# A change to a kernel

A Trainium2 kernel in raw Bass. Each change is traced through the code before it is run; then its result is given, and at the end why.

## The inputs

From the reference program:

~~~python
kernel_name = 'mk_seq_preln_d4_jaxref_r8_4e0b3b'
~~~

The reference program's inputs, by name, type and shape:

~~~text
L0_attn_x: float32 [16, 512, 128]
L0_attn_qkv_w: float32 [128, 384]
L0_attn_qkv_b: float32 [384]
L0_attn_out_w: float32 [128, 128]
L0_attn_out_b: float32 [128]
L0_attn_norm1_w: float32 [128]
L0_attn_norm2_w: float32 [128]
L0_attn_mlp_w1: float32 [128, 512]
L0_attn_mlp_b1: float32 [512]
L0_attn_mlp_w2: float32 [512, 128]
L0_attn_mlp_b2: float32 [128]
L0_ffn_W_r: float32 [128, 128]
L0_ffn_W_k: float32 [128, 128]
L0_ffn_W_v: float32 [128, 128]
L0_ffn_mu_r: float32 [128]
L0_ffn_mu_k: float32 [128]
L1_attn_Wq: float32 [128, 16, 64]
L1_attn_Wkv_down: float32 [128, 32]
L1_attn_Wk_up: float32 [32, 16, 64]
L1_attn_Wv_up: float32 [32, 16, 64]
L1_attn_Wout: float32 [16, 64, 128]
L1_ffn_router_w0: float32 [128, 32]
L1_ffn_wg0: float32 [32, 128, 64]
L1_ffn_wu0: float32 [32, 128, 64]
L1_ffn_wd0: float32 [32, 64, 128]
L1_ffn_router_w1: float32 [128, 32]
L1_ffn_wg1: float32 [32, 128, 64]
L1_ffn_wu1: float32 [32, 128, 64]
L1_ffn_wd1: float32 [32, 64, 128]
L2_attn_Wq: float32 [128, 128]
L2_attn_bq: float32 [128]
L2_attn_Wk: float32 [128, 128]
L2_attn_bk: float32 [128]
L2_attn_Wv: float32 [128, 128]
L2_attn_bv: float32 [128]
L2_attn_Wo: float32 [128, 128]
L2_attn_bo: float32 [128]
L2_ffn_router_w: float32 [8, 128]
L2_ffn_expert_weights: float32 [8, 128, 128]
L3_attn_norm_w: float32 [128]
L3_attn_in_proj_w: float32 [772, 128]
L3_attn_conv_w: float32 [512, 4]
L3_attn_conv_b: float32 [512]
L3_attn_dt_bias: float32 [4]
L3_attn_A_log: float32 [4]
L3_attn_D_param: float32 [4]
L3_attn_gate_w: float32 [256]
L3_attn_out_proj_w: float32 [128, 256]
L3_ffn_gamma1: float32 [128]
L3_ffn_Wq: float32 [128, 128]
L3_ffn_bq: float32 [128]
L3_ffn_Wdown: float32 [128, 64]
L3_ffn_bdown: float32 [64]
L3_ffn_Wup: float32 [64, 256]
L3_ffn_bup: float32 [256]
L3_ffn_Wo: float32 [128, 128]
L3_ffn_bo: float32 [128]
L3_ffn_gamma2: float32 [128]
L3_ffn_Wg: float32 [128, 8]
L3_ffn_bg: float32 [8]
L3_ffn_We: float32 [8, 128, 128]
~~~

## The kernel

This version passes the check below. Parts that the changes do not touch are left out, as marked.

~~~python
from contextlib import ExitStack
import numpy as np
import concourse.bass as bass
from concourse import mybir
ALU = mybir.AluOpType
ACT = mybir.ActivationFunctionType
AX = mybir.AxisListType.X
F32 = mybir.dt.float32
BF16 = mybir.dt.bfloat16
U32 = mybir.dt.uint32
I32 = mybir.dt.int32
SEQS, T, D = 16, 512, 128
TAPS = 4
PAD = TAPS - 1
# ... lines 15 to 38 left out
def program(nc, dram, x_in, out, sorted_x, sorted_y, kept_x, routes, returns, starts):
    with ExitStack() as ctx:
# ... lines 41 to 56 left out
        F = pair_sb("f", [P, PAD + T])
# ... lines 58 to 74 left out
        def cut(q, at, *shape):
            n = int(np.prod(shape))
            assert at + n <= 7168
            v = arena[q][:, at:at + n]
            names = " ".join("abc"[:len(shape)])
            kw = {k: s for k, s in zip("abc", shape)}
            return v.rearrange(f"p ({names}) -> p {names}", **kw) if len(shape) > 1 else v
        twin = [ctx.enter_context(nc.psum_tensor(f"twin{i}", [P, 2, 512], F32)) for i in range(4)]
        bank = [twin[i // 2][:, i % 2] for i in range(8)]
        def pb(q, b):
            return bank[4 * q + b]
        def pb3(q, b, n=4):
            return bank[4 * q + b].rearrange("p (t d) -> p t d", t=n)
# ... lines 88 to 95 left out
                if len(self) == len(pool_of_signals):
                    pool_of_signals.append(ctx.enter_context(nc.semaphore(f"signal{len(self)}")))
                self[name] = pool_of_signals[len(self)]
                return self[name]
        setup = {name: ctx.enter_context(nc.semaphore(name)) for name in ("weights_loaded", "absorbed", "exp_a", "zeros",
                                                                          "fronts_clear")}
        loaded_first = [name for name in dram if name not in EXPERTS_ONLY]
        with nc.Block() as block:
            @block.sync
            def _(sp):
                for name in loaded_first:
                    sp.dma_start(W[name], dram[name]).then_inc(setup["weights_loaded"], 16)
                sp.wait_ge(setup["weights_loaded"], 16 * len(loaded_first))
            @block.gpsimd
            def _(pool):
                pool.memset(minus_half[:], -0.5)
                pool.memset(zeros[:], 0.0).then_inc(setup["zeros"], 1)
                for q in PAIR:
                    pool.memset(normed[q], 0.0)
                for q in PAIR:
                    pool.memset(VA[q][:], 1.0)
                    pool.memset(F[q][:], 0.0)
            @block.tensor
            def _(pe):
                pe.wait_ge(setup["weights_loaded"], 16 * len(loaded_first))
                for h in range(H):
                    o, c = HD1 * (h % 2), h // 2
                    last = pe.matmul(bank[h % 2][:, (h // 2) * LAT:(h // 2 + 1) * LAT], W["l1_wq_t"][o:o + HD1, c],
                                     W["l1_wk_t"][o:o + HD1, c], start=True, stop=True)
                for h in range(H):
                    o, c, g, j = HD1 * (h % 2), h // 2, h // HG, h % HG
                    last = pe.matmul(bank[2 + h % 2][LAT * j:LAT * (j + 1), g * P:(g + 1) * P],
                                     W["l1_wv_t"][o:o + HD1, c], W["l1_wout"][o:o + HD1, c],
                                     start=True, stop=True)
                last.then_inc(setup["absorbed"], 1)
            @block.vector
            def _(dve):
                dve.wait_ge(setup["absorbed"], 1)
                aq = absorbed_q[:].rearrange("p g (k two c) -> p two (g k) c", k=2, two=2)
                for par in range(2):
                    dve.tensor_copy(aq[:, par], bank[par][:, 0:8 * LAT].rearrange("p (h c) -> p h c", c=LAT))
                for j in range(HG):
                    of_head = slice(LAT * j, LAT * (j + 1))
                    dve.tensor_copy(absorbed_o[of_head], bank[2 + j % 2][of_head].rearrange("p (g d) -> p g d", g=HG))
                dve.tensor_scalar(one_minus_mu[:], W["l0f_mu"], -1.0, 1.0, ALU.mult, ALU.add)
                dve.tensor_tensor(taps_in[:], W["l3_cw"], W["l3_win"][:, DI:DI + 4 * P].unsqueeze(1).broadcast_to(
                    [P, TAPS, 4 * P]), ALU.mult)
                dve.wait_ge(setup["exp_a"], 1)
                dve.tensor_scalar(neg_a[:], neg_a[:], -1.0, None, ALU.mult)
            @block.scalar
            def _(act):
                act.wait_ge(setup["weights_loaded"], 16 * len(loaded_first))
                act.activation(neg_a[:], W["l3_alog"], ACT.Exp).then_inc(setup["exp_a"], 1)
                act.wait_ge(setup["zeros"], 1)
                for rows in sorted_x:
                    fronts = rows[0:NE1 * REGION].rearrange("(e r) d -> e r d", r=REGION)[:, 0:BLOCK]
                    act.dma_start(fronts.rearrange("e (p i) d -> p e (i d)", i=2),
                                  zeros[:].unsqueeze(1).broadcast_to([P, NE1, 2 * D])
                                  ).then_inc(setup["fronts_clear"], 16)
        l0_k4 = [cut(q, 0, HG, T) for q in PAIR]
        l0_q4 = [cut(q, 2048, HG, T) for q in PAIR]
        l0_kcs = [cut(q, 4096, NT, 2, P) for q in PAIR]
        l0_qcs = [cut(q, 5120, 2, T) for q in PAIR]
        l0_st = [cut(q, 6144, (NT - 1) * 2 * (H * (DH + 1) + 24)).rearrange("p (c s d) -> p c s d", c=NT - 1, s=2)
                 for q in PAIR]
        l0_spare = [got[q][:].rearrange("p n d -> p (n d)") for q in PAIR]
        l0_q = [l0_spare[q][:, 1536:2048] for q in PAIR]
        l0_pt = [ring[:, 2 * n:2 * n + 2] for n in range(3)] + [
            l0_spare[q][:, 512:1536].rearrange("p (e t) -> p e t", e=2) for q in PAIR]
        l0_inv = [HR[n][:].rearrange("p t d -> p (t d)") for n in range(2)]
        l0_tmp = [HR[q][:].rearrange("p t d -> p (t d)")[:, 0:2 * H * (DH + 1)].rearrange("p (s c) -> p s c", s=2)
                  for q in PAIR]
        l0_y = [[B[q][:].rearrange("p t d -> p (t d)"), cut(q, 4096, T), cut(q, 4608, T), l0_q[q]] for q in PAIR]
        VAT = [VA[q][:, 0:NT * H * (DH + 1)].rearrange("p (t h c) -> p t h c", t=NT, h=H) for q in PAIR]
        l0_gelu = [cut(q, 0, 4, T) for q in PAIR]
        at_q = [cut(q, 0, HG, T) for q in PAIR]
        at_lat = [cut(q, 2048, T) for q in PAIR]
        at_lv = [cut(q, 2560, NT, LAT) for q in PAIR]
        at_rows = [cut(1, 5760 + 256 * n, 256).bitcast(BF16) for n in range(2)]
        at_split = [cut(n, 6272, 256).bitcast(BF16).rearrange("p (i j r) -> p i j r", i=NT, j=HG) for n in range(2)]
# ... lines 176 to 182 stand in the diff
        at_kq = [(B[q][:].rearrange("p t d -> p (t d)"), HR[q][:].rearrange("p t d -> p (t d)")) for q in PAIR]
        at_pt["l2"] = ([cut(q, 4768, 2, T) for q in PAIR] + [ring[:, 2 * n:2 * n + 2] for n in range(3)])
        at_shift = [cut(q, 5792, NT, HG, LAT) for q in PAIR]
        at_y = [[t[q][:].rearrange("p t d -> p (t d)") for t in (A, B, HR)] + [cut(q, 6656, T)] for q in PAIR]
        mo_lg = [cut(q, 0, 8, NE1) for q in PAIR]
        mo_ex = [cut(q, 256, 8, NE1) for q in PAIR]
        mo_m8 = [cut(q, 512, 8, 8) for q in PAIR]
        mo_i8 = [cut(q, 576, 8, 8) for q in PAIR]
        mo_if = [cut(q, 640, 8, 8) for q in PAIR]
        mo_w = [cut(q, 704, 4, 8) for q in PAIR]
        mo_c = [cut(q, 736, 8, NE1) for q in PAIR]
        mo_t = [cut(q, 992, 8, NE1) for q in PAIR]
        mo_c3 = [cut(q, 1248, 8 * 48) for q in PAIR]
        mo_ct = [cut(q, 1632, 512) for q in PAIR]
        mo_ones = [cut(q, 1248, 128).bitcast(BF16).rearrange("p (t c) -> p t c", t=NT) for q in PAIR]
        mo_rank = [cut(q, 1632, NT, GROUPS * NE1) for q in PAIR]
        mo_fb = [cut(q, 2656, 2, T) for q in PAIR]
        ma_xc = [cut(q, 0, 4, T) for q in PAIR]
        ma_xt = [cut(q, 2048, NT, DI) for q in PAIR]
        ma_bt = [cut(q, 3072, NT, P) for q in PAIR]
        ma_xd = [cut(q, 3584, NT, DI) for q in PAIR]
        ma_z = [cut(q, 4608, NT, DI) for q in PAIR]
        ma_y = [cut(q, 5632, NT, DI) for q in PAIR]
        ma_sm = [cut(q, 6656, 16, 16) for q in PAIR]
        ma_tmp = [cut(q, 6912, DI) for q in PAIR]
        ht_q = [cut(q, 0, NT, D) for q in PAIR]
        ht_pr = [cut(q, 512, 2048) for q in PAIR]
        ht_pool = [[cut(q, 4736, 2048), ring[:].rearrange("p a t -> p (a t)")[:, 0:2048]] for q in PAIR]
        ht_kv = [cut(q, 4224, 2, 2 * D) for q in PAIR]
        ht_sc = [cut(q, 2560, NT, H, H) for q in PAIR]
        ht_o = [cut(q, 3584, NT, D) for q in PAIR]
        ht_sm = [cut(q, 4096, 2, NT * H) for q in PAIR]
        ht_dt = [cut(q, 4224, T) for q in PAIR]
        ex_in = [t[q][:].rearrange("p t d -> p (t d)") for t in (A, B, HR) for q in PAIR]
        ex_wd = [cut(g, 0, NE1 * P) for g in range(GROUPS)]
        ex_out = [cut(0, 4096 + T * i, T) for i in range(3)]
        ex_w = [cut(1, 4096 + T * i, 2, 2 * P) for i in range(3)]
        ex_turned = [cut(1, 5632 + T * i, T) for i in range(2)]
        ex_silu = [cut(1, 6656 + 2 * P * i, 2 * P) for i in range(2)]
        flat = ring[:].rearrange("p a t -> p (a t)")
        ex_h = [flat[:, 2 * P * i:2 * P * (i + 1)] for i in range(2)]
        ex_routes = flat[:, 512:1280].rearrange("p (s c) -> p s c", s=SEQS)
        ex_back = flat[:, 1280:1792].rearrange("p (s c) -> p s c", s=SEQS)
        ex_one = flat[:, 1792:2304].rearrange("p (n e) -> p n e", e=NE1)
        ex_tab = [flat[:, 2304 + 64 * i:2368 + 64 * i].rearrange("p (g e) -> p g e", g=GROUPS) for i in range(8)]
        ex_start = flat[:, 2816:2820].rearrange("p (v g) -> p v g", v=2)
        ex_start_i = flat[:, 2820:2824].bitcast(I32)
        ex_delta = flat[:, 2832:2896].rearrange("p (g e) -> p g e", g=GROUPS)
        ex_found = flat[:, 2896:2912]
        ident, ident_b = W["ident"], W["ident_b"]
        LN = ("ln", 1e-5)
        norms_of_layer = [[LN, ("rms", 1e-6, D), ("rms", 1e-6, D)], [LN], [LN], [LN], [LN], [LN],
                          [LN, ("rms", 1e-5, D), ("rms", 1e-5, DI)], [LN, ("rms", 1e-6, D), ("rms", 1e-6, D)]]
        def clear_signals():
            numbers = sorted(s.num for s in pool_of_signals)
            assert numbers == list(range(numbers[0], numbers[-1] + 1)), numbers
            nc.vector.sem_clear(range(numbers[0], numbers[-1] + 1))
            nc.all_engine_barrier()
        def forget(pool, *signals):
            for signal in signals:
                pool.dma_reset(range(signal.num, signal.num + 1))
        def send_rows(pool, sg):
            for q in PAIR:
                for n in range(SLOTS_OF_SEQ):
                    r = n % (NT * GROUPS)
                    pool.indirect_dma_start(sorted_x[r % GROUPS],
                                            bass.IndirectOffsetOnAxis(ap=slot_of[:, q, n:n + 1], axis=0),
                                            normed[q][:, r // GROUPS], None).then_inc(sg["m_sent"], 16)
        def fetch_rows(pool, sg, numbers):
            for m in numbers:
                q, n = divmod(m, SLOTS_OF_SEQ)
                pool.indirect_dma_start(got[q][:, n], None, sorted_y,
                                        bass.IndirectOffsetOnAxis(ap=back[:, q, n:n + 1].bitcast(U32), axis=0)
                                        ).then_inc(sg["m_got"], 16)
        for first, last in PARTS:
            if first == L1_EXPERTS + 1:
                sg = Signals()
                with nc.Block(no_gpsimd_drain=True) as block:
                    @block.sync
                    def _(sp):
# ... lines 263 to 322 left out
                    def _(pe):
                        def turn_rows(u):
# ... lines 325 to 327 left out
                            for n in range(NT):
                                i = pe.transpose(bank[u % 2][:, P * n:P * (n + 1)], ex_in[u % AHEAD][:, P * n:P * (n + 1)],
                                                 ident)
                            i.then_inc(sg["e_turn"], 1)
                        def gate_and_up(u):
# ... lines 333 to 336 left out
                            for part in range(2):
                                for b in range(2):
                                    i = pe.matmul(bank[2 + u % 2][HID * b:HID * (b + 1), BLOCK * part:BLOCK * (part + 1)],
# ... lines 340 to 362 left out
                    def _(act):
                        for u in range(UNITS + 1):
                            if u < UNITS:
# ... lines 366 to 368 left out
                                act.activation(ex_turned[u % 2], bank[u % 2], ACT.Copy).then_inc(sg["e_turned"], 1)
                            if u >= 1:
# ... lines 371 to 374 left out
                                act.activation(ex_silu[v % 2], bank[2 + v % 2][:, 0:BLOCK], ACT.Silu
                                               ).then_inc(sg["e_silu"], 1)
                    @block.vector
                    def _(dve):
# ... lines 379 to 431 left out
                        for u in range(UNITS + 1):
                            if u < UNITS:
# ... lines 434 to 437 left out
                                dve.tensor_tensor(ex_h[u % 2], ex_silu[u % 2], bank[2 + u % 2][:, BLOCK:2 * BLOCK],
# ... lines 439 to 450 left out
            with nc.Fori(0, SEQS // 2) as pair:
                sg = Signals()
                with nc.Block(no_gpsimd_drain=True) as block:
# ... lines 454 to 493 left out
                    def _(pool):
# ... lines 495 to 508 left out
                        def l1_masks():
# ... lines 510 to 528 left out
                            for c in range(-2, QUARTETS + 1):
                                split(c + 1)
                                for u in range(STEPS_OF):
                                    mask("l1", c, u)
                        def l2_masks():
# ... lines 534 to 537 left out
                            for c in range(QUARTETS):
                                for u in range(STEPS_OF):
                                    mask("l2", c, u)
# ... lines 541 to 593 left out
                    def _(dve):
# ... lines 595 to 628 left out
                        def twin_attention(tag, beside):
                            def maxima(c, u):
# ... lines 631 to 634 left out
                                for e in range(2):
                                    j = 2 * (u % 2) + e
                                    at = 0
                                    for i in TILES_OF[u // 2]:
                                        w = P * (i + 1)
                                        into = at_nmax[c % 4][:, i, j:j + 1] if tag == "l1" else at_shift[c % 2][
# ... lines 641 to 646 left out
                            def divide(c):
# ... lines 648 to 651 left out
                                if tag == "l1":
                                    dve.wait_ge(sg["l1_values"], 3 * (c + 1))
                                    dve.tensor_tensor(at_y[q][g], bank[6], at_inv[tag], ALU.mult).then_inc(sg["l1_y"], 1)
                                else:
                                    dve.tensor_tensor(at_y[q][g], at_y[q][g], at_inv[tag], ALU.mult).then_inc(sg["l2_y"], 1)
                            def shift(c):
# ... lines 658 to 661 left out
                                dve.tensor_tensor(at_q4[q][:, g], at_q4[q][:, g], bank[7],
                                                  ALU.add).then_inc(sg["l2_shifted"], 1)
                            for c in range(-2, QUARTETS + 1):
                                for u in range(STEPS_OF):
                                    maxima(c + 2, u)
                                    beside(c, u)
                                    if tag == "l2" and u == 1:
                                        shift(c + 1)
                                    if u == (2 if tag == "l1" else 3):
                                        divide(c - 1)
                        def l0_attention():
# ... lines 673 to 710 left out
                            def take_states(q):
                                for c in range(NT - 1):
                                    dve.wait_ge(sg["l0_state_mm"], (NT - 1) * q + c + 1)
                                    s_ps = bank[STATE_BANK[q][c]][:, 0:2 * H * (DH + 1)].rearrange("p (s c) -> p s c", s=2)
# ... lines 715 to 755 left out
                        def l0_channel_mix():
                            for q in PAIR:
                                layernorm_apply(q, "c_a")
                            for q in PAIR:
                                dve.wait_ge(sg["c_f"], q + 1)
                                for s in range(2):
                                    done(dve.tensor_scalar(l0_qcs[q][:, s], F[q][:, PAD - 1:PAD - 1 + T], one_minus_mu[:, s:s + 1], None,
                                                           ALU.mult))
                                    dve.scalar_tensor_tensor(l0_qcs[q][:, s], F[q][:, PAD:], W["l0f_mu"][:, s:s + 1],
# ... lines 765 to 775 left out
                        def l1_attention():
                            for q in PAIR:
                                layernorm_apply(q, "l1_a")
                            def take_latents(q):
                                dve.wait_ge(sg["l1_lat_mm"], q + 1)
                                dve.tensor_copy(at_lat[q], bank[7 - q]).then_inc(sg["l1_lat"], 1)
                            def take_latent_values(q):
                                dve.wait_ge(sg["l1_lv_mm"], q + 1)
                                dve.tensor_copy(at_lv[q], bank[4 + 3 * q][:, 0:NT * LAT].rearrange(
# ... lines 785 to 792 left out
                            twin_attention("l1", beside)
# ... lines 794 to 885 left out
                        def l2_attention():
# ... lines 887 to 905 left out
                            twin_attention("l2", beside)
# ... lines 907 to 912 left out
                        def gated_input(q, e, k, tag, used):
# ... lines 914 to 916 left out
                            dve.tensor_tensor(mo_fb[q][:, e % 2], F[q][:, PAD:], pb(q, 1 + e % 2),
# ... lines 918 to 1159 left out
                    def _(act):
                        top = [0]
                        def to_f(q, wait, n, ready, scale=1.0, b=0):
                            act.wait_ge(sg[wait], n)
                            act.activation(F[q][:, PAD:], pb(q, b), ACT.Copy, scale=scale).then_inc(sg[ready], 1)
                        def twin_attention(tag, beside):
                            act.preload_act_table_set("natural_log_exp_and_others")
                            def exponents(c, u):
# ... lines 1168 to 1174 left out
                                act.activation(at_pt[tag][n % len(at_pt[tag])][:, :, 0:w],
                                               twin[SLOT["scores_t", c, u] % 3][:, :, 0:w],
                                               ACT.Exp, scale=1.0 if tag == "l1" else DH ** -0.5).then_inc(sg[tag + "_exp"], 1)
                            def take_values(c):
# ... lines 1179 to 1182 left out
                                act.activation(at_y[q][g], bank[6], ACT.Copy).then_inc(sg["l2_taken"], 1)
                            def invert(c):
# ... lines 1185 to 1189 left out
                                act.activation(at_inv[tag], bank[7], ACT.Ln).then_inc(sg[tag + "_log"], 1)
                                act.wait_ge(sg[tag + "_log"], c + 1)
                                act.activation(at_inv[tag], at_inv[tag], ACT.Exp, scale=-1.0).then_inc(sg[tag + "_inverse"], 1)
                            def take_max_rows(c):
# ... lines 1194 to 1196 left out
                                act.activation(at_rows[c % 2], bank[7].bitcast(BF16)[:, 0:T],
                                               ACT.Copy).then_inc(sg["l1_max_rows"], 1)
                            for c in range(-2, QUARTETS + 1):
                                for u in range(STEPS_OF):
                                    exponents(c, u)
                                    beside(c, u)
                                    if tag == "l1" and u == 1:
                                        invert(c - 1)
                                    if tag == "l1" and u == 2:
                                        take_max_rows(c + 1)
                                    if tag == "l2" and u == 1:
                                        take_values(c - 1)
                                    if tag == "l2" and u == 2:
# ... lines 1210 to 1215 left out
                        def l0_attention():
# ... lines 1217 to 1223 left out
                            def take_rows(n):
                                q, j, s = n // 8, n % 8 // 2, n % 2
                                act.wait_ge(sg["l0_rows_mm"], n + 1)
                                act.activation((l0_k4, l0_q4)[s][q][:, j], bank[ROWS_BANK[q][n % 2]], ACT.Relu,
                                               bias=W["l0_b4"][:, HG * s + j:HG * s + j + 1]).then_inc(sg["l0_rows"], 1)
                            def invert(c):
# ... lines 1230 to 1232 left out
                                act.activation(l0_inv[c % 2], bank[6 + c % 2], ACT.Ln, bias=W["l0_eps"][:, 0:1]
# ... lines 1234 to 1239 left out
                            for c in range(QUARTETS + 2):
# ... lines 1241 to 1243 left out
                                if 1 <= c < QUARTETS + 1:
                                    act.wait_ge(sg["l0_av"], c)
                                    act.activation(l0_y[(c - 1) // HG][(c - 1) % HG], bank[4 + (c - 1) % 2], ACT.Copy
# ... lines 1247 to 1265 left out
                        def l1_attention():
                            def take_turned(q):
                                act.wait_ge(sg["l1_turn"], q + 1)
                                act.activation(F[q][:, PAD:], bank[6 + q], ACT.Copy).then_inc(sg["l1_f"], 1)
                            def take_queries(n):
                                act.wait_ge(sg["l1_q_mm"], n + 1)
                                act.activation(at_q[n // HG][:, n % HG], bank[QUERY_BANK[n]], ACT.Copy,
# ... lines 1273 to 1281 left out
                            twin_attention("l1", beside)
# ... lines 1283 to 1287 left out
                        def l2_attention():
# ... lines 1289 to 1304 left out
                            twin_attention("l2", beside)
# ... lines 1306 to 1375 left out
                    def _(pe):
# ... lines 1377 to 1381 left out
                        def tokens_by(q, b, w, width):
                            for t in range(NT):
                                i = pe.matmul(pb(q, b)[:, t * width:(t + 1) * width],
                                              F[q][:, PAD + t * P:PAD + (t + 1) * P], w, start=True, stop=True)
                            return i
                        def twin_attention(tag, row_sets, of_value, beside):
# ... lines 1388 to 1398 left out
                            def scores(c, u):
                                if not 0 <= c < QUARTETS:
                                    return
                                if tag == "l2" and u == 0:
                                    pe.wait_ge(sg[f"l2_rows{c // HG}{c % HG}"], 16 * 2 * HG)
                                if tag == "l1" and u == 0:
                                    pe.wait_ge(sg["l1_q"], c + 1)
                                    pe.wait_ge(sg["l1_lat"], c // HG + 1)
                                if (tag, c, u) == ("l1", 0, 2):
                                    pe.wait_ge(sg["l1_lv"], 1)
                                if (tag, c, u) == ("l1", 0, 4):
                                    pe.wait_ge(sg["l1_q"], 4)
                                keys, queries = row_sets(c)
                                s = slot("scores", c, u)
                                at = 0
                                for i in TILES_OF[u // 2]:
                                    w = P * (i + 1)
                                    for e in range(2):
                                        r = rows_of(2 * (u % 2) + e)
                                        last = pe.matmul(s[:, e, at:at + w], queries[r, P * i:P * (i + 1)], keys[r, 0:w],
                                                         start=(at == 0), stop=True, skip_group_check=True)
                                    at += w
                                last.then_inc(sg[tag + "_scores"], 1)
                            def scores_t(c, u):
                                if not 0 <= c < QUARTETS:
                                    return
                                keys, queries = row_sets(c)
                                if tag == "l2" and u == 0:
                                    pe.wait_ge(sg["l2_shifted"], c + 1)
                                s = slot("scores_t", c, u)
                                at = 0
                                for m in KEYS_OF[u // 2]:
                                    w = T - P * m
                                    for e in range(2):
                                        r = rows_of(2 * (1 - u % 2) + e)
                                        last = pe.matmul(s[:, e, at:at + w], keys[r, P * m:P * (m + 1)], queries[r, P * m:T],
                                                         start=(at == 0), stop=(tag == "l2"), skip_group_check=True)
                                    at += w
                                if tag == "l1":
                                    if u == 0:
                                        pe.wait_ge(sg["l1_max_rows"], c + 1)
                                    at = 0
                                    for m in KEYS_OF[u // 2]:
                                        w = T - P * m
                                        for e in range(2):
                                            r = rows_of(2 * (1 - u % 2) + e)
                                            last = pe.matmul(s[:, e, at:at + w], W["ones_b"][r], at_rows[c % 2][r, P * m:T],
                                                             start=False, stop=True, skip_group_check=True)
                                        at += w
                                last.then_inc(sg[tag + "_scores_t"], 1)
                            def weigh(c, b, into, weights):
                                at = 0
                                for m in KEYS_OF[b]:
                                    w = T - P * m
                                    for j in range(HG):
                                        n = STEPS_OF * c + 2 * b + 1 - j // 2
                                        last = pe.matmul(bank[into][rows_of(j), P * m:T], weights(m, j),
                                                         at_pt[tag][n % len(at_pt[tag])][:, j % 2, at:at + w],
                                                         start=(m == 0), stop=(m == NT - 1), skip_group_check=True)
                                    at += w
                                return last
                            def sums(c, b):
                                if not 0 <= c < QUARTETS:
                                    return
                                pe.wait_ge(sg["l1_masked"], STEPS_OF * c + 2 * b + 2)
                                if b == 0:
                                    pe.wait_ge(sg["l1_max_rows"], min(c + 2, QUARTETS))
                                    if c >= 1:
                                        pe.wait_ge(sg["l1_log"], c)
                                last = weigh(c, b, 7, lambda m, j: W["ones"][:, 0:LAT])
                                if b == 2:
                                    last.then_inc(sg["l1_sums"], 1)
                            def values(c, b):
                                if not 0 <= c < QUARTETS:
                                    return
                                q, g = divmod(c, HG)
                                pe.wait_ge(sg[tag + "_masked"], STEPS_OF * c + 2 * b + 2)
                                if b == 0 and c >= 1:
                                    pe.wait_ge(sg["l1_y" if tag == "l1" else "l2_taken"], c)
                                if (tag, c, b) == ("l1", 0, 0):
                                    pe.wait_ge(sg["l1_q"], QUARTETS)
                                weigh(c, b, 6, lambda m, j: of_value(q, m, HG * g + j)).then_inc(sg[tag + "_values"], 1)
                            def turn_max(c):
                                if not 0 <= c < QUARTETS:
# ... lines 1483 to 1489 stand in the diff
                                        last = pe.transpose(bank[7].bitcast(BF16)[:, P * i:P * (i + 1)],
                                                            at_split[c % 2][:, i].rearrange("p j r -> p (j r)"), ident_b)
                                else:
                                    pe.wait_ge(sg["l2_max"], STEPS_OF * (c + 1))
                                    for i in range(NT):
                                        last = pe.transpose(bank[7][:, P * i:P * (i + 1)],
                                                            at_shift[c % 2][:, i].rearrange("p j r -> p (j r)"), ident)
                                last.then_inc(sg[tag + "_max_turned"], 1)
                            def spread_sums(c):
                                if not 0 <= c < QUARTETS:
                                    return
# ... lines 1501 to 1506 stand in the diff
                                for u in range(STEPS_OF):
                                    scores_t(c, u)
                                    scores(c + 2, u)
                                    beside(c, u)
                                    if tag == "l1":
                                        if u == 0:
                                            values(c - 1, 1)
                                        elif u == 1:
                                            sums(c - 1, 2)
                                        elif u == 2:
                                            turn_max(c + 1)
                                            values(c - 1, 2)
                                        elif u == 3:
                                            sums(c, 0)
                                        elif u == 4:
                                            values(c, 0)
                                        else:
                                            sums(c, 1)
                                    elif u == 0:
                                        values(c - 1, 1)
                                    elif u == 1:
                                        turn_max(c + 1)
                                        values(c - 1, 2)
                                    elif u == 2:
                                        spread_sums(c - 1)
                                    elif u == 4:
                                        values(c, 0)
                        def l0_attention():
                            for q in PAIR:
                                turn(q, B[q], "l0_b", q + 1, "l0_turn")
                            for q in PAIR:
                                pe.wait_ge(sg["l0_f"], q + 1)
                                pe.matmul(pb(q, 0), W["l0_wqkv"][:, 0:D], F[q][:, PAD:], start=True,
                                          stop=True).then_inc(sg["l0_q_mm"], 1)
                                for half in range(2):
                                    for u in range(2):
                                        t = 2 * half + u
                                        i = pe.matmul(pb(q, 2 + half)[:, u * 2 * D:(u + 1) * 2 * D],
                                                      F[q][:, PAD + t * P:PAD + (t + 1) * P], W["l0_wqkv"][:, D:3 * D],
                                                      start=True, stop=True)
                                    i.then_inc(sg["l0_kv_mm"], 1)
                            def rows_of(g):
                                return slice(LAT * g, LAT * (g + 1))
                            def project_rows(n):
                                q, j, s = n // 8, n % 8 // 2, n % 2
                                if n < 8:
                                    pe.wait_ge(sg["l0_f"], 2)
                                if n % 8 >= 2:
                                    pe.wait_ge(sg["l0_rows"], n - 1)
                                pe.matmul(bank[ROWS_BANK[q][n % 2]], W[("l0_wk4", "l0_wq4")[s]][:, j], F[q][:, PAD:],
                                          start=True, stop=True).then_inc(sg["l0_rows_mm"], 1)
                            def scores(n):
                                c4, half = divmod(n, 2)
                                q, j = divmod(c4, HG)
                                if half == 0:
                                    pe.wait_ge(sg["l0_rows"], 16 if q else 8)
                                if n == 1:
                                    pe.wait_ge(sg["l0_kcs"], 1)
                                if n >= 2:
                                    pe.wait_ge(sg["l0_probt"], n - 1)
                                for c in range(NT):
                                    tok = slice(P * c, P * (c + 1))
                                    for e in range(2):
                                        r = rows_of(2 * half + e)
                                        i = pe.matmul(twin[n % 2][:, e, tok], l0_k4[q][r, j, tok], l0_q4[q][r, j, tok],
                                                      start=(c == 0), stop=True, skip_group_check=True)
                                i.then_inc(sg["l0_scores"], 1)
                            def states(q):
                                pe.wait_ge(sg["l0_kcs"], q + 1)
                                pe.wait_ge(sg["l0_q"], 2)
                                for c in range(NT - 1):
                                    if c == 2:
                                        pe.wait_ge(sg["l0_state_taken"], q + 1)
                                    into = bank[STATE_BANK[q][c]]
                                    for s in range(2):
                                        i = pe.matmul(into[:, s * H * (DH + 1):(s + 1) * H * (DH + 1)],
                                                      l0_kcs[q][:, c, s], VA[q][:, H * (DH + 1) * c:H * (DH + 1) * (c + 1)],
                                                      start=True, stop=True)
                                    i.then_inc(sg["l0_state_mm"], 1)
                            def values(c4):
# ... lines 1587 to 1592 left out
                                into = bank[4 + c4 % 2]
# ... lines 1594 to 1606 left out
                            def spread_norms(c4):
# ... lines 1608 to 1613 left out
                                pe.matmul(bank[6 + c4 % 2], W["sel_sum"], l0_y[q][j], start=True, stop=True
# ... lines 1615 to 1644 left out
                            for q in PAIR:
                                pe.wait_ge(sg["l0_f3"], q + 1)
                                for m in range(4):
                                    if m >= 2:
                                        pe.wait_ge(sg["l0_gelu"], 4 * q + m - 1)
                                    pe.matmul(pb(q, 2 + m % 2), W["l0_w1"][:, m * P:(m + 1) * P], F[q][:, PAD:], start=True,
# ... lines 1651 to 1676 left out
                        def l1_attention():
                            def turn_input(q):
                                pe.wait_ge(sg["l1_a"], q + 1)
                                for t in range(NT):
                                    i = pe.transpose(bank[6 + q][:, t * P:(t + 1) * P], A[q][:, t], ident)
                                i.then_inc(sg["l1_turn"], 1)
                            def latents(q):
                                pe.wait_ge(sg["l1_f"], q + 1)
                                pe.matmul(bank[7 - q], W["l1_wd4"], F[q][:, PAD:], start=True,
                                          stop=True).then_inc(sg["l1_lat_mm"], 1)
                            def latent_values(q):
                                for t in range(NT):
                                    i = pe.matmul(bank[4 + 3 * q][:, t * LAT:(t + 1) * LAT],
                                                  F[q][:, PAD + t * P:PAD + (t + 1) * P], W["l1_wd4"][:, 0:LAT],
                                                  start=True, stop=True)
                                i.then_inc(sg["l1_lv_mm"], 1)
                            def queries(n):
                                pe.matmul(bank[QUERY_BANK[n]], absorbed_q[:, n % HG], F[n // HG][:, PAD:], start=True,
# ... lines 1695 to 1733 left out
                            twin_attention("l1", row_sets, of_value, beside)
# ... lines 1735 to 1756 left out
                        def l2_attention():
                            for q in PAIR:
                                turn(q, A[q], "l2_a", q + 1, "l2_turn", b=3)
                            for q in PAIR:
                                pe.wait_ge(sg["l2_f"], q + 1)
                                for s, w in enumerate(("l2_wk", "l2_wq")):
                                    pe.matmul(pb(q, s), W[w], F[q][:, PAD:], start=True,
# ... lines 1764 to 1772 left out
                            twin_attention("l2", row_sets, of_value, beside)
                            for q in PAIR:
                                pe.wait_ge(sg["l2_y"], 2 * HG)
# ... lines 1776 to 1812 left out
                        def l3_mamba():
# ... lines 1814 to 1818 left out
                            for q in PAIR:
                                for c in range(4):
                                    if c >= 2:
                                        pe.wait_ge(sg["l3_xc"], 4 * q + c - 1)
                                    for k in range(TAPS):
                                        i = pe.matmul(pb(q, c % 2), taps_in[:, k, c * P:(c + 1) * P], F[q][:, k:k + T],
                                                      start=(k == 0), stop=(k == TAPS - 1))
                                    i.then_inc(sg["l3_xb_mm"], 1)
                                for half in range(2):
                                    if half:
                                        pe.wait_ge(sg["l3_z"], 2 * q + 1)
                                    for u in range(2):
                                        t = 2 * half + u
                                        i = pe.matmul(pb(q, 2)[:, u * DI:(u + 1) * DI], F[q][:, PAD + t * P:PAD + (t + 1) * P],
# ... lines 1833 to 1904 left out
                        def l3_ffn():
                            for q in PAIR:
                                turn(q, B[q], "f_b", q + 1, "f_turn")
                            for q in PAIR:
                                pe.wait_ge(sg["f_f"], q + 1)
                                pe.matmul(pb(q, 0)[0:64], W["l3f_wd"], F[q][:, PAD:], start=True,
# ... lines 1911 to 2082 left out
~~~

## The check

Each version is built for the chip and then run in the instruction-level simulator with its race detector on. The run must end, and the outputs must be finite and agree with the reference within bounds. A version can fail by a data race, a semaphore race, a deadlock, NaN or inf, wrong values, a read of memory that it has not written, or a refusal by the build. The simulator fills memory that was never written with NaN and refuses most reads of bytes that still belong to an earlier tile.

## Change 1, to the kernel above

~~~diff
--- before.py
+++ after.py
@@ -176,7 +176,7 @@
         at_rest = [cut(1, 6528 + 16 * n, NT, HG) for n in range(2)]
         at_nmax = [cut(1, 6560 + 16 * n, NT, HG) for n in range(4)]
         at_pt = {"l1": [cut(n // 3, 2688 + 1024 * (n % 3), 2, T) for n in range(STEPS_OF)]}
-        at_inv = {"l1": cut(0, 5760, T), "l2": F[1][:, PAD:]}
+        at_inv = {"l1": cut(0, 5760, T), "l2": bank[7]}
         at_k4 = [cut(q, 0, HG, T) for q in PAIR]
         at_q4 = [cut(q, 2048, HG, T) for q in PAIR]
         at_va = [cut(q, 4096, NT, H * (DH + 1) + 24) for q in PAIR]
@@ -1483,7 +1483,7 @@
                                     return
                                 inverted = c - (1 if tag == "l1" else 2)
                                 if inverted >= 1:
-                                    pe.wait_ge(sg[tag + "_log"], inverted)
+                                    pe.wait_ge(sg["l1_log" if tag == "l1" else "l2_y"], inverted)
                                 if tag == "l1":
                                     pe.wait_ge(sg["l1_part"], 5 * (c + 1))
                                     for i in range(NT):
@@ -1501,6 +1501,8 @@
                                 q, g = divmod(c, HG)
                                 pe.wait_ge(sg["l2_taken"], c + 1)
                                 pe.wait_ge(sg["l2_shifted"], min(c + 3, QUARTETS))
+                                if c >= 1:
+                                    pe.wait_ge(sg["l2_y"], c)
                                 pe.matmul(bank[7], W["sel_sum"], at_y[q][g], start=True, stop=True
                                           ).then_inc(sg["l2_sums"], 1)
                             for c in range(-2, QUARTETS + 1):
~~~

### Trace

1. The hunks.
   - Hunk 1: `at_inv["l2"]` moves from SBUF `F[1][:, PAD:]` to PSUM `bank[7]`, i.e. `twin[3][:, 1]`.
   - Hunk 2: in `turn_max`, the l2 wait before bank 7 is rewritten changes from `l2_log` to `l2_y`, same count `inverted`. The l1 form is unchanged.
   - Hunk 3: `spread_sums(c)` gains a wait `l2_y >= c` when `c >= 1`.

2. Hunk 1, legality. The printed users are `act.activation(at_inv[tag], bank[7], ACT.Ln)`, `act.activation(at_inv[tag], at_inv[tag], ACT.Exp, scale=-1.0)` and `dve.tensor_tensor(at_y[q][g], at_y[q][g], at_inv[tag], ALU.mult)`. The first two now run in place on bank 7. The Trainium skill's PSUM page lets ScalarE write PSUM in a 4-byte dtype, and `twin` is F32. The multiply has one PSUM input; `at_y` is cut from A, B, HR or the arena, all SBUF. That meets the limit of one PSUM tensor input. Shapes are [P, 512] in all three. `bank` is defined before `at_inv`, and no space is added.

3. Is the in-place chain ordered on ScalarE? Ln increments `l2_log`, then `act.wait_ge(sg[tag + "_log"], c + 1)` precedes Exp. For c=0 the count is 1, for c=7 it is 8, so Exp reads finished Ln data. The wait of Ln on `l2_sums` and of divide on `l2_inverse` are in omitted lines 1185-1189 and 648-651. Both dependencies existed with the SBUF buffer, because divide already read Exp's result and Ln already read the matmul's bank.

4. Who overwrites bank 7 while the inverse lives there? PE iteration c runs `turn_max(c+1)` at u=1 and `spread_sums(c-1)` at u=2. Thus the bank sequence is turn(0), turn(1), turn(2), sums(0), turn(3), sums(1), ..., turn(7), sums(5), sums(6), sums(7).
   - turn(3) has `inverted = 1` and waits `l2_y >= 1`, which is divide(0). The live inverse is that of sums(0), so this fits.
   - turn(7) waits `l2_y >= 5`, divide(4), after sums(4). Correct.
   - turn(0) to turn(2) have `inverted` -2, -1, 0 and wait on nothing new; no inverse exists yet.
   The old `l2_log` alone would not have shown Exp and divide finished; the new signal comes from the last reader.

5. Is `spread_sums` covered? sums(0) waits `l2_shifted >= 3`, so shift(2), the reader of turn(2), is finished. sums(5) waits for 8 shifts and `l2_y >= 5`, already met by turn(7)'s wait. At the tail no turn lies between: sums(6) waits `l2_y >= 6`, divide(5), the reader of inverse 5; sums(7) waits 7, divide(6). With `l2_shifted` capped at 8, hunk 3 is what protects these two. Each names exactly the preceding inverse.

6. Can bank 7 collide between VectorE and ScalarE? shift(c+1) reads bank 7 before sums(c-1) is written, through `l2_shifted`. Ln(c-1) follows sums(c-1). divide(c-1) follows Exp. The next turn waits for divide, and its shift follows the turn. Every pair of engines is in one chain, so no printed pair overlaps on the bank.

7. Is `l2_y` a sound signal? The printed increment is the l2 branch of divide, one per quartet on VectorE in order c=0..7, reaching 8; PE's final `wait_ge(sg["l2_y"], 2 * HG)` agrees. A count of n therefore means divides 0..n-1 completed.

8. Could the longer wait deadlock? PE at iteration c, u=1 needs divide(c-2), which VectorE reaches in iteration c-1, u=3. Before it stand maxima(c+1, 0..3), fed by scores issued by PE in iteration c-1, and shift(c), fed by turn_max(c) of iteration c-1, u=1. The inverse needs sums(c-2), issued by PE at c-1, u=2. ScalarE's take_values(c-2) needs values(c-2, 2), issued at c-1, u=1. All producers precede the waiting PE instruction. For c=2: divide(0) belongs to iteration 1. For c=8: sums(7) needs divide(6), in iteration 7. ScalarE's printed exponents in iteration c-1 depend on scores_t already issued. The exact place of invert is in omitted lines 1210-1215, but divide(c-1) already waited for it in its own iteration. No cycle appears.

9. What happens around the loop? The entry transposes into banks 3 and 7 precede turn(0) as before. At the exit PE waits `l2_y >= 8` before continuing, so the last inverse has been read. `F[1]` merely loses writes; l2 rewrites F through `to_f` patterns elsewhere, and no printed line reads the inverse from it. The l2 `beside` bodies are omitted; whether they touch bank 7 is unseen.

10. Matmul bits: VectorE and ScalarE writes leave `has_written` alone, and `spread_sums` uses `start=True` over all 512 columns, while the fp32 transposes overwrite. ScalarE data in the bank is never accumulated onto.

11. No fault was found. The riskiest access is sums(7) overwriting inverse 6, closed by `pe.wait_ge(sg["l2_y"], c)`; for turns, the `l2_y` wait closes it. The forecast is a pass, with remaining doubt in the omitted lines.

Verdict before the run: it passes the check (chance of passing: 90 in 100).

### Result

The version passed the check. It also gave the right result on a Trainium2 chip.

## Why change 1 passed

A near version failed with a data race:

~~~text
PsumBankConflict: PSUM bank conflict (core 0): PE WRITE(twin3) and the earlier DVE READ(twin3) both use PSUM bank 7, partitions 0-31, and nothing orders them: the earlier instruction is DVE instruction #5076 and engine PE is only synchronized with DVE instructions through #5075.
Prior Instruction I-11794 : DVE TensorTensor wait:S[signal39]>=6 out=[dt.float32@b1_set:[[512, 128], [1, 512]]] in=[dt.float32@b1_set:[[512, 128], [1, 512]], dt.float32@twin3_set+512:[[1024, 128], [1, 512]]] op=AluOpType.mult  update:S[signal40]++1
[cut]
~~~

From that version to this one:

~~~diff
--- before.py
+++ after.py
@@ -1502,4 +1502,6 @@
                                 pe.wait_ge(sg["l2_taken"], c + 1)
                                 pe.wait_ge(sg["l2_shifted"], min(c + 3, QUARTETS))
+                                if c >= 1:
+                                    pe.wait_ge(sg["l2_y"], c)
                                 pe.matmul(bank[7], W["sel_sum"], at_y[q][g], start=True, stop=True
                                           ).then_inc(sg["l2_sums"], 1)
~~~

Bank 7 now carries turned maxima, spread sums and the inverse, and the last reader of each inverse is the divide multiply on `at_inv[tag]`, which increments `l2_y`. In mid-loop `turn_max` rewrites the bank first; its new wait, for example `l2_y >= 5` at turn 7, covers divide 4.

The easy place to break is the tail. After `spread_sums(5)` no turn remains, and `pe.wait_ge(sg["l2_shifted"], min(c + 3, QUARTETS))` is capped at 8, which `spread_sums(5)` already required. Only `pe.wait_ge(sg["l2_y"], c)` makes `spread_sums(6)` wait for divide 5 and `spread_sums(7)` for divide 6.

The near version lacks that wait. Its message names a VectorE `mult` that waits for `signal39` at 6 and reads `twin3_set+512`, which is bank 7. A wait of 6 fits the divide of quartet 5 on `l2_inverse`, so the unnamed PE write is likely the matmul of `spread_sums(6)`. PE was synchronized through #5075, one instruction short of #5076.

The deciding rule comes from the message and the Trainium skill's PSUM page: two engines on one bank and quadrant must be ordered.

The trace in hindsight. The forecast was right. Step 5 decided it: it found that at the tail no turn lies between the sums, that `l2_shifted` is capped at 8, and that hunk 3 protects `spread_sums(6)` and `spread_sums(7)`. The near version's message agrees, with its wait of 6 on the divide. Recounted, the order turn 7, sums 5, sums 6, sums 7 and the counts 1, 5, 6 and 7 hold.

Steps 3, 8 and 9 rested partly on left-out lines: divide's wait on the inverse, the place of `invert`, and the l2 `beside` bodies. The passing run settles for the simulator that these give no deadlock or reported conflict; the separate chip run gave the right result.

To carry over. When a result is moved into a PSUM bank that other stages rewrite, list every writer in issue order through the last trips, and check that each waits for the previous value's last reader. A capped wait such as `min(c + 3, QUARTETS)`, or a guard in a stage that stops earlier, does not cover the tail.
